# A change to a kernel

A Trainium2 kernel in raw Bass. Each change is traced through the code before it is run; then its result is given, and at the end why.

## The inputs

From the reference program:

~~~python
kernel_name = 'mk_xattn_ffn_d1_seqx_r2_444e0b'
~~~

The reference program's inputs, by name, type and shape:

~~~text
x: float32 [4, 2048, 512]
ctx_512: float32 [4, 77, 256]
L0_xattn_Wq: float32 [512, 512]
L0_xattn_bq: float32 [512]
L0_xattn_Wk: float32 [256, 512]
L0_xattn_bk: float32 [512]
L0_xattn_Wv: float32 [256, 512]
L0_xattn_bv: float32 [512]
L0_xattn_Wo: float32 [512, 512]
L0_xattn_bo: float32 [512]
L0_ffn_gate_w: float32 [8, 512]
L0_ffn_expert_w: float32 [8, 512, 512]
~~~

## The kernel

This version passes the check below. Parts that the changes do not touch are left out, as marked.

~~~python
import math
from contextlib import ExitStack
import concourse.bass as bass
from concourse import mybir
F32, F32R, F16, BF16, I32 = (mybir.dt.float32, mybir.dt.float32r, mybir.dt.float16,
                             mybir.dt.bfloat16, mybir.dt.int32)
ALU = mybir.AluOpType
ACT = mybir.ActivationFunctionType
X = mybir.AxisListType.X
P = 128
B, LQ, DM = 4, 2048, 512
LK, DC = 77, 256
H = 16
DK = DM // H
E = 8
EPS = 1e-5
KT = DM // P
CT = DC // P
HG = P // DK
TPC = 4
CH = TPC * P
NCHUNK = B * LQ // CH
CPB = NCHUNK // B
P_DVE = 2
KR = 3 * DK + 1
VR = 96
VC = DK + 1
NTOK = B * LQ
REGION = NTOK + P
ROW = DM + 3
C_RSTD, C_NMR, C_ID = DM, DM + 1, DM + 2
NTILE = NTOK // P + E
UNROLL = 8
NAHEAD = 2
# ... lines 35 to 116 left out
WB, SB = 4, 2
# ... lines 118 to 125 left out
        assert [s for s in _pe if s[0] in _kinds] == [s for s in _table if s[0] in _kinds]
# ... lines 127 to 130 left out
class Chunk:
    def __init__(self, b, c):
        self.b, self.c = b, c
    def plus(self, k):
        return Chunk(self.b, self.c + k)
    @property
    def static(self):
        return isinstance(self.b, int)
    @property
    def n(self):
        return self.b * CPB + self.c
    @property
    def slot(self):
        return self.c % CPB
    @property
    def batch(self):
        return self.b + self.c // CPB
    def is_(self, k):
        return self.static and self.n == k
    @property
    def before_loop(self):
        return self.static and self.n <= 0
    def steps(self, table=STEPS):
        i = self.n if self.static else 1
        if i >= NCHUNK - 1 and id(table) in ENDINGS:
            return ENDINGS[id(table)][i - NCHUNK + 1]
        if i < 1:
            return STARTS[id(table)][i + 1]
        return steps_of(i < NCHUNK - 1, i < NCHUNK, True, i < NCHUNK - 2, table, not self.static)
    def number(self, what, kinds):
        own = [s for s in self.steps() if s[0] in kinds]
        first, second, full = (len([s for s in t if s[0] in kinds])
                               for t in (STEPS_FIRST, STEPS_ZERO, steps_of(True, True, True)))
        k = own.index(what)
        if self.is_(-1):
            return k
        if self.is_(0):
            return first + k
        if self.is_(NCHUNK):
            before = len([s for s in STEPS_LAST if s[0] in kinds])
            return first + second + full * (NCHUNK - 2) + before + k
        return (self.n - 1) * full + (first + second + k)
def build(nc, x, ctx, Wq, bq, Wk, bk, Wv, bv, Wo, bo, gate_w, expert_w, out):
    es = ExitStack()
    sems = {}
    def sb(name, shape, dt=F32, stack=es):
        return stack.enter_context(nc.sbuf_tensor(name, shape, dt))
    def sem(name):
        if name not in sems:
            sems[name] = es.enter_context(nc.semaphore(name))
        return sems[name]
    def wait_alone(eng, name, value):
        eng.wait_ge(sem(name), value)
        eng.sem_inc(sem("waited_alone"))
    def steps(eng, name):
        n = [0]
        def do(ins):
            n[0] += 1
            ins.then_inc(sem(name), 1)
            eng.wait_ge(sem(name), n[0])
# ... lines 191 to 193 left out
    out_rows = out.rearrange("b s d -> (b s) d")
    ident = sb("ident", [P, P])
    base = sb("base", [P, E])
    inv = sb("inv", [P, 8])
    scl = sb("scl", [P, 8])
    S_K, S_WQ, S_V, S_WO, S_G, S_WG, S_E = range(7)
# ... lines 200 to 250 left out
    def at(name, shape, dt, where, more=0):
        return nc.alloc_sbuf_tensor_at(name, shape, dt, offset=low + place[where] + more)
# ... lines 253 to 261 left out
    e_w = slot_at("e_w", [P, E, 2, KT, DM], F16, 0)
# ... lines 263 to 270 left out
    def scatter_tile(par, t):
        nc.gpsimd.indirect_dma_start(
            out=rows, out_offset=bass.IndirectOffsetOnAxis(ap=slot[:, par, t:t + 1], axis=0),
            in_=pay[:, par, t, :], in_offset=None).then_inc(sem(f"scattered{par}"), 16)
# ... lines 275 to 280 left out
    def load_keys(eng, b, dst, name, parts=range(3)):
        for part in parts:
            half = part // 2
            for j in range(HG):
                src = k_nat[half][j * DK:(j + 1) * DK, :, bass.ds(b, 1), :].rearrange("p g a s -> p (g a) s")
                eng.dma_start(dst[part * DK:(part + 1) * DK, j:H:HG, :], src).then_inc(sem(name), 16)
# ... lines 287 to 298 left out
    row = at("row", [P, UNROLL, ROW], F32, "cc")
    tab = at("tab", [P, 2, NTILE], I32, "q_st", 16384 - 576)
    def first_row(sp, t):
        return sp.value_load(tab[0:1, 0, bass.ds(t, 1)], min_val=0, max_val=E * REGION)
    def load_rows(sp, first, u):
        sp.dma_start(row[:, u, :], rows[bass.ds(first, P), :]).then_inc(sem(f"row_in{u}"), 16)
    with ExitStack() as st:
        q_st = at("q_st", [P, H, CH], F16, "q_st")
        nmT = at("nmT", [H, CH], F16, "nmT")
        pf = at("pf", [LK, HG, CH], F32, "pf")
        pp = [at(f"p_{s}", [VR, 2, HG, CH], F16, "pp", n * 8192) for n, s in enumerate(("hi", "lo"))]
# ... lines 310 to 312 left out
        def late(name, shape, dt=F32):
            size = 4 * math.prod(shape[1:])
            used_up[0] += -(-size // 32) * 32
            assert used_up[0] <= 16384 - 576
            return at(name, shape, dt, "q_st", used_up[0] - -(-size // 32) * 32)
# ... lines 318 to 321 left out
        nti = late("nti", [P, E], I32)
# ... lines 323 to 327 left out
        pads = late("pads", [P, E], I32)
        sbank = [st.enter_context(nc.psum_tensor(f"scoresT{c}", [P, 512], F32)) for c in range(SB)]
        obank = [st.enter_context(nc.psum_tensor(f"pv{c}", [P, 512], F32)) for c in range(2)]
        wbank = [st.enter_context(nc.psum_tensor(f"work{c}", [P, 512], F32)) for c in range(WB)]
        blk = st.enter_context(nc.Block())
        def spare(name, shape, dt, where):
            return at(name, shape, dt, "spare", where)
        raw_q = at("raw_q", [P, KT, DM], F32, "cc")
        raw_o = at("raw_o", [P, KT, DM], F32, "xt3")
        woT = at("woT", [P, KT, DM], F32, "cT")
        cx = at("cx", [LK, B, DC], F32, "pf")
        raw_k = at("raw_k", [P, CT, DM], F32, "pf", 4096)
        kf = at("kf", [P, KT, B, LK], F32, "q_st")
        raw_v = spare("raw_v", [P, CT, DM], F32, 0)
        cxT = spare("cxT", [P, CT, B, LK], F32, 4096)
        bmat = spare("bmat", [P, 2, KT, P], F32, 6592)
        wgT = spare("wgT", [E, DM], F32, 10688)
        gT = spare("gT", [P, KT, E], F32, 12736)
        wgf = spare("wgf", [P, KT, E], F32, 12864)
        g8 = spare("g8", [E, DM], F32, 12992)
# ... lines 348 to 353 left out
        mo = spare("mo", [P, KT], F32, 15712)
# ... lines 355 to 361 left out
        ebuf = [slot_at(f"ebuf_{n}", [P, 2, DM], F32, 5 + n, SLOT // 2) for n in range(2)]
        scale_bank = sbank[1]
        v_bank = [obank[1], obank[0], sbank[0], sbank[1]]
# ... lines 365 to 370 left out
        def piece(p):
            return pieces[bass.ds(2 * p, 2), :, :].rearrange("a p h -> p a h")
        full = steps_of(True, True, True)
        assert len([st_ for st_ in full if st_[0] in BANKED]) % WB == 0
        def use(i, *what):
            return i.number(what, BANKED)
        def bank_of(i, *what):
            j = i if i.static else Chunk(0, 1)
            return wbank[j.number(what, BANKED) % WB]
        def iterations(eng, iteration):
            iteration(Chunk(0, -1))
            iteration(Chunk(0, 0))
            with eng.Fori(0, B - 1) as b:
                for c in range(CPB):
                    iteration(Chunk(b, c + 1))
            for c in range(CPB):
                iteration(Chunk(B - 1, c + 1))
        def has_ln(i):
            return not i.static or i.n + 2 < NCHUNK
        class OwnCount:
            def __init__(self, per):
                self.per, self.before, self.done, self.base = per, 0, 0, 0
            def begin(self, i):
                if not i.static:
                    if i.c == 1:
                        self.before += self.done
                    else:
                        assert self.done == self.per, self.done
                    self.base = (i.n - 1) * self.per + self.before
                else:
                    self.before += self.done + (self.per * (CPB * (B - 1) - 1) if i.n == NCHUNK - 3 else 0)
                    self.base = self.before
                self.done = 0
            def value(self):
                return self.base + self.done
# ... lines 406 to 411 stand in the diff
                sp.dma_start(dst, src).then_inc(sem(name), 16)
            def prologue():
                load(cx[:], ctx.rearrange("b s d -> s b d"), "ld_cx")
                load(raw_k[:], Wk.rearrange("(t p) n -> p t n", p=P), "ld_wk")
                for t in range(TPC):
                    load(xt[0][:, t, :], x[0, t * P:(t + 1) * P, :], "x_in0" if t == TPC - 1 else f"x_first{t}")
# ... lines 418 to 422 left out
                load(bo_rep[:], bo.rearrange("(a n) -> a n", a=1).to_broadcast([P, DM]), "ld_bo_rep")
# ... lines 424 to 430 left out
            def stack_queries(i, g):
                if i.is_(-1) and g >= 2:
                    return
                if g % 2 and not i.is_(-1):
                    wait_alone(sp, "scores_ready", H * i.n + (g + 1) * HG)
                if g % 2 or i.static:
                    sp.wait_ge(sem("work_used"), use(i, "Q", g) + 1)
                if g % 2:
                    stack_pair(g // 2)
            def stack_pair(pair):
                for part, half in ((0, 0), (1, 1), (2, 0)):
                    for j in range(HG):
                        sp.dma_start(
                            q_st[part * DK:(part + 1) * DK, 2 * pair * HG + j:2 * (pair + 1) * HG:HG, :],
                            q[half][j * DK:(j + 1) * DK, 2 * pair:2 * pair + 2, :])\
                            .then_inc(sem(f"q_stacked{pair}"), 16)
            def load_piece(i):
                wait_alone(sp, "e_summed", sum_number(i, 0) - 1)
                par = sum_par(i, 0)
                sp.dma_start(ebuf[par][:], piece(i.n + 1)).then_inc(sem(f"e_pre{par}"), 16)
            def iteration(i):
                if not i.is_(-1) and not i.is_(NCHUNK):
                    sp.wait_ge(sem("work_used"), use(i, "NM") + 1)
                    sp.dma_start(q_st[3 * DK:KR, :, :], nmT[:])\
                        .then_inc(sem("max_stacked"), 16)
                if i.is_(0):
                    sp.wait_ge(sem("work_used"), use(i.plus(-1), "Q", KT - 1) + 1)
                    stack_pair(1)
                if not i.static or 1 <= i.n <= NCHUNK - 3:
                    n = i.plus(2)
                    wait_alone(sp, "work_used", use(i.plus(-1), "O", TPC - 1) + 1)
                    sp.dma_start(xt[n.slot][:],
                                 xv[bass.ds(n.n, 1), :, :, :].rearrange("a p t d -> p (a t) d"))\
                        .then_inc(sem(f"x_in{n.slot}"), 16)
                if i.slot == 0 and 0 <= (i.n if i.static else 1) < NCHUNK:
                    wait_alone(sp, "stack_built", i.batch + 1)
                    load_keys(sp, i.batch + 1, k_next, "keys_in")
# ... lines 468 to 472 left out
                if i.is_(NCHUNK - 1):
                    sp.wait_ge(sem("work_used"), use(i.plus(-1), "M", KT - 1, TPC - 1) + 1)
                    sp.wait_ge(sem("max_stacked"), 16 * NCHUNK)
                    for half in range(2):
                        sp.wait_ge(sem(f"q_stacked{half}"), 16 * 3 * HG * NCHUNK)
                    for e in range(E - 1):
                        sp.dma_start(er[e][:], expert_w[e].rearrange("(t p) h -> p t h", p=P))\
                            .then_inc(sem(f"e_in{e}"), 16)
            prologue()
            iterations(sp, iteration)
            sp.wait_ge(sem("keys_in"), 16 * 3 * HG * B)
            sp.wait_ge(sem("pads_ready"), 1)
            sp.wait_ge(sem("pool_experts"), ZEROS_MADE)
            for e in range(E):
                end = sp.value_load(pads[0:1, e:e + 1], min_val=0, max_val=E * REGION)
                sp.dma_start(rows[bass.ds(end, P), :], zrow[:]).then_inc(sem("region_ended"), 16)
            sp.wait_ge(sem("work_used"), use(Chunk(B - 1, CPB), "TT") + 1)
            firsts = [first_row(sp, u) for u in range(NAHEAD)]
            sp.wait_ge(sem("padded"), 16)
            sp.wait_ge(sem("region_ended"), 16 * E)
            for par in range(2):
# ... lines 494 to 499 stand in the diff
            def do(ins):
                own.done += 1
                ins.then_inc(sem("pool_step"), 1)
                wait_alone(pool, "pool_step", own.value())
            def ln(n):
                wait_alone(pool, "ln_stats", n.n + 1)
# ... lines 506 to 508 left out
                do(nc.gpsimd.tensor_tensor(nmr[:], mv[:, :, 0], rstd[:], ALU.mult))
                nc.gpsimd.tensor_scalar(nmr[:], nmr[:], -1.0, None, ALU.mult).then_inc(sem("factors_ready"), 1)
                nc.gpsimd.tensor_tensor(std[:, n.slot % 2, :], ve[:], rstd[:], ALU.mult).then_inc(sem("std_ready"), 1)
            def x_plus_bo(i, t):
                if t == 0:
                    wait_alone(pool, "xn_ready", TPC * (i.n + 1))
                if i.is_(0) and t == 0:
                    pool.wait_ge(sem("work_used"), use(i, "DB") + 1)
                nc.gpsimd.tensor_tensor(xt[i.slot][:, t, :], xt[i.slot][:, t, :], bo_rep[:], ALU.add)\
                    .then_inc(sem("x_plus_bo"), 1)
            def prologue():
                do = steps(pool, "pool_prep")
                do(nc.gpsimd.memset(ident[:], 0.0))
                nc.gpsimd.affine_select(out=ident[:], in_=ident[:], compare_op=ALU.not_equal, fill=1.0, base=0,
# ... lines 523 to 528 left out
                pool.nop().then_inc(sem("k_now_clear"), 1)
# ... lines 530 to 550 left out
            def iteration(i):
                own.begin(i)
                for kind, *at in i.steps(GPSIMD):
# ... lines 554 to 558 left out
                    elif kind == "LN":
                        ln(Chunk(0, 0))
# ... lines 561 to 570 left out
                    elif kind == "P":
                        p_lo(nc.gpsimd, pool, i, *at).then_inc(sem("p_lo_pool"), 1)
                        if at == [KT - 1, HG - 1] and i.slot == CPB - 1 and not i.is_(NCHUNK - 1):
# ... lines 574 to 576 left out
                    elif kind == "G":
                        row_factors(i.plus(-1), pool, do)
                    else:
                        scatter(i.plus(-1), pool)
            prologue()
            unread = rows[E * REGION + P:E * REGION + 2 * P, :]
            for par in range(2):
# ... lines 584 to 589 stand in the diff
                              allow_small_or_imprecise_dtypes=True))
            do(nc.gpsimd.iota(row_p[:], pattern=[[0, 1]], base=0, channel_multiplier=1,
                              allow_small_or_imprecise_dtypes=True))
            do(nc.gpsimd.memset(zrow[:], 0.0))
            do(nc.gpsimd.memset(zrow[:, C_ID:C_ID + 1].bitcast(I32), 1 << 20))
            for n in range(3):
                ins = nc.gpsimd.memset(sums[n][:, 0:4], 0.0)
            do(ins)
            pool.nop().then_inc(sem("e_consts"), 1)
# ... lines 599 to 601 left out
            nc.gpsimd.tensor_scalar(jump[:], sums[0][:, 4:], -float(P), float(REGION), ALU.mult, ALU.add)
            for n in range(3):
                do(nc.gpsimd.tensor_tensor(sums[n + 1][:, 4:], sums[n][:, 4:], sums[n][:, 4 - 2 ** n:4 + E - 2 ** n],
                                           ALU.add))
            do(nc.gpsimd.tensor_scalar(pair[:, 1, :], sums[3][:, 4:], row_p[:], None, ALU.is_le))
            do(nc.gpsimd.tensor_tensor(pair[:, 0, :], pair[:, 1, :], jump[:], ALU.mult))
            do(nc.gpsimd.tensor_tensor(pair[:, :, 0:4], pair[:, :, 0:4], pair[:, :, 4:8], ALU.add))
            do(nc.gpsimd.tensor_tensor(pair[:, :, 0:2], pair[:, :, 0:2], pair[:, :, 2:4], ALU.add))
            do(nc.gpsimd.tensor_tensor(cols[:], pair[:, :, 0], pair[:, :, 1], ALU.add))
            do(nc.gpsimd.tensor_scalar(start[:], row_p[:], float(P), None, ALU.mult))
            do(nc.gpsimd.tensor_tensor(cols[:, 0:1], cols[:, 0:1], start[:], ALU.add))
# ... lines 613 to 615 left out
            last = Chunk(B - 1, CPB - 1)
            par = last.slot % 2
            for half in range(2):
                two = slice(2 * half, 2 * half + 2)
                wait_alone(pool, "ln2_half", half + 1)
                do(nc.gpsimd.tensor_tensor(pay[:, par, two, C_RSTD], ve2[:, two], pows[:, 0, two], ALU.pow))
                do(nc.gpsimd.tensor_tensor(mv2[:, two, 1], mv2[:, two, 0], pay[:, par, two, C_RSTD], ALU.mult))
                do(nc.gpsimd.tensor_scalar(pay[:, par, two, C_NMR], mv2[:, two, 1], -1.0, None, ALU.mult))
                wait_alone(pool, "slot_ready", last.n + 1)
                for t in (2 * half, 2 * half + 1):
                    scatter_tile(par, t)
            pool.wait_ge(sem("padded"), 16)
            for par in range(2):
                pool.wait_ge(sem(f"scattered{par}"), 16 * TPC * (NCHUNK // 2) + 16)
        @blk.tensor
        def _(pe):
            HL = ((0, 0), (1, 0), (0, 1))
            def sum_of(dst, pairs):
                for n, (a, b_) in enumerate(pairs):
                    ins = nc.tensor.matmul(dst, a, b_, start=n == 0, stop=n == len(pairs) - 1)
                return ins
            def value_heads(b):
                if b == 0:
# ... lines 639 to 645 left out
            def context(k):
# ... lines 647 to 649 left out
                for b in range(B):
                    ins = nc.tensor.transpose(sbank[k][:, b * LK:(b + 1) * LK], cx[:, b, k * P:(k + 1) * P],
                                              ident[0:LK, 0:LK])
                ins.then_inc(sem("cx_filled"), 1)
            def gate():
                pe.wait_ge(sem("gate_centred"), 1)
                for k in range(KT):
                    ins = nc.tensor.transpose(obank[0][:, k * E:(k + 1) * E], g8[:, k * P:(k + 1) * P], ident[0:E, 0:E])
                ins.then_inc(sem("g_filled"), 1)
            def keys(g):
# ... lines 660 to 663 left out
                sum_of(wbank[g][:, 0:B * LK], [(raw_k[:, k, g * P:(g + 1) * P], cxT[:, k, :, :]) for k in range(CT)])\
                    .then_inc(sem("k_filled"), 1)
            def scale_step(kind):
                if kind == "AT":
                    pe.wait_ge(sem("ma_ready"), 2)
                    nc.tensor.transpose(scale_bank[0:2, 0:P], ma[:], ident[:]).then_inc(sem("a_turned"), 1)
# ... lines 670 to 674 left out
                if kind == "BT":
                    pe.wait_ge(sem("mb_ready"), 1)
                    pe.wait_ge(sem("scale_a"), 1)
                    nc.tensor.transpose(scale_bank[0:4, 0:P], mb[:], ident[:]).then_inc(sem("b_turned"), 1)
# ... lines 679 to 683 left out
            def product(dst, a, bm, first=True, final=True):
                for n, (ia, ib) in enumerate(HL):
                    ins = nc.tensor.matmul(dst, a[ia], bm[ib], start=first and n == 0, stop=final and n == 2)
                return ins
            def used(i, *what):
                pe.wait_ge(sem("work_used"), use(i, *what) + 1)
            def transposed(ps, src):
                for k in range(KT):
                    ins = nc.tensor.transpose(ps[:, k * P:(k + 1) * P], src[:, k * P:(k + 1) * P], ident[:])
                return ins
            def scores(i, g, j):
                n = g * HG + j
                if i.is_(0) and n == 0:
                    pe.wait_ge(sem("v_split"), B)
# ... lines 698 to 706 left out
                nc.tensor.matmul(sbank[n % SB][0:LK, :], k_now[0:KR, n, :], q_st[0:KR, n, :], start=True, stop=True)\
                    .then_inc(sem("scores_ready"), 1)
            def values(i, g):
# ... lines 710 to 714 left out
                for h in range(2):
                    pe.wait_ge(sem("normalised"), 2 * G + h + 1)
                    for t in (2 * h, 2 * h + 1):
                        for j in range(HG):
                            col = ((t % 2) * HG + j) * VC
                            for n, (ip, iv) in enumerate(HL):
                                ins = nc.tensor.matmul(obank[h][:, col:col + VC],
                                                       pp[ip][:, g % 2, j, t * P:(t + 1) * P],
# ... lines 723 to 725 left out
            def banked(i, kind, *at):
# ... lines 727 to 729 left out
                else:
                    pe.wait_ge(sem("work_used"), k - WB + 1)
# ... lines 732 to 755 left out
                if kind == "E":
# ... lines 757 to 759 left out
                    for f in range(KT):
                        ins = nc.tensor.transpose(ps[:, f * P:(f + 1) * P], er[e][:, f, k * P:(k + 1) * P], ident[:])
                    return ins
                if kind == "NM":
                    used(i.plus(-1), "M", KT - 1, TPC - 1)
                    for t in range(TPC):
                        ins = nc.tensor.transpose(ps[0:H, t * P:(t + 1) * P], negmax[:, t, :], ident[:])
# ... lines 767 to 778 left out
                if kind == "DW":
                    k, = at
                    for f in range(KT):
                        ins = nc.tensor.transpose(ps[:, f * P:(f + 1) * P], raw_o[:, f, k * P:(k + 1) * P], ident[:])
# ... lines 783 to 786 left out
                if kind == "DG":
                    used(i, "DT")
                    for k in range(KT):
                        ins = nc.tensor.transpose(ps[:, k * E:(k + 1) * E], wgT[:, k * P:(k + 1) * P], ident[0:E, 0:E])
# ... lines 791 to 805 left out
                if kind == "TT":
                    pe.wait_ge(sem("columns_ready"), 1)
                    for n in range(2):
                        ins = nc.tensor.transpose(ps[0:1, n * P:(n + 1) * P], cols[:, n:n + 1], ident[:])
# ... lines 810 to 818 left out
                if i.is_(NCHUNK - 3):
                    pe.wait_ge(sem("e_maxed"), 1)
                    ins = nc.tensor.transpose(ps[0:1, P:2 * P], mx_e[:], ident[:])
# ... lines 822 to 825 left out
            def iteration(i):
                for kind, *at in i.steps():
                    if kind == "S":
                        scores(i, *at)
                    elif kind == "PV":
                        values(i, *at)
                    elif kind in first:
                        first[kind](*at)
                    elif kind in ("AT", "AB", "BT", "BB"):
                        scale_step(kind)
# ... lines 836 to 841 stand in the diff
                with nc.allow_non_contiguous_dma(reason="two bias vectors by feature"):
                    act.dma_start(bvec[:, BK, :], bk.rearrange("(t p) -> p t", p=P)).then_inc(sem("ld_bk"), 16)
                    act.dma_start(bvec[:, BQ, :], bq.rearrange("(t p) -> p t", p=P)).then_inc(sem("ld_bq"), 16)
                act.dma_start(g8[:], gate_w).then_inc(sem("ld_gate"), 16)
            def clear(n):
                act.wait_ge(sem("zero_ready"), 1)
                flat = pp[n][:].rearrange("p a j s -> p (a j s)").bitcast(F32)
                nc.scalar.activation(flat, zero[0:VR, :].to_broadcast([VR, HG * CH]), ACT.Copy)
            def context():
                act.wait_ge(sem("cx_filled"), 1)
                nc.scalar.activation(cxT[:, 0, :, :], sbank[0][:, 0:B * LK].rearrange("p (b s) -> p b s", b=B), ACT.Copy)\
                    .then_inc(sem("cxT0"), 1)
            def keys(g):
# ... lines 855 to 857 left out
                nc.scalar.activation(kf[:, g, :, :], wbank[g][:, 0:B * LK].rearrange("p (b s) -> p b s", b=B),
                                     ACT.Identity, bias=bvec[:, BK, g:g + 1]).then_inc(sem("k_drained"), 1)
            def first_rows(t):
                normalised_x(Chunk(0, 0), t)
# ... lines 862 to 866 left out
            def key_hi():
                act.wait_ge(sem("scale_a"), 1)
                act.wait_ge(sem("k_nat_clear"), 1)
                scaled(k_nat[0][:, :, 0:B, :], kf[:], S_K).then_inc(sem("k_hi"), 1)
# ... lines 871 to 879 left out
            def bias_columns():
                act.wait_ge(sem("ld_bias"), 2 * 16)
                nc.scalar.activation(bmat[:], bvec[:, BO:BV + 1, :].unsqueeze(3).to_broadcast([P, 2, KT, P]),
                                     ACT.Copy).then_inc(sem("bmat_ready"), 1)
            act.nop().then_inc(sem("exp_done"), SB)
# ... lines 885 to 889 left out
            def sum_piece(i, k):
# ... lines 891 to 895 left out
                else:
                    loads = 1 if i.before_loop else i.b * (CPB // 2) + (i.c + 1) // 2 + 1
                    act.wait_ge(sem(f"e_pre{par}"), 16 * loads)
                if not i.before_loop or k >= 2:
                    act.wait_ge(sem("e_summed"), sum_number(i, k) - 1)
                nc.scalar.activation(ebuf[par][:], src, ACT.Abs, accum_out=e_sum[:, bass.ds(sum_number(i, k), 1)])\
                    .then_inc(sem("e_summed"), 1)
            first = {"PZ": clear, "CA": context, "KE": keys, "XN": first_rows, "WQ": query_weight, "KH": key_hi, "DV": value_hi, "WO": output_weight, "BV": bias_columns}
            def iteration(i):
                for kind, *at in i.steps(SCALAR):
# ... lines 906 to 909 left out
                    elif kind == "X":
                        act.wait_ge(sem("work_filled"), use(i, "T", *at) + 1)
                        normalised_x(i.plus(2), *at)
                    elif kind in SPLIT:
                        act.wait_ge(sem("work_filled"), use(i, kind, *at) + 1)
                        ps = bank_of(i, kind, *at)
                        if kind == "E":
                            e, k = at
                            if (e, k) == (0, 0):
                                act.wait_ge(sem("e_scale"), 1)
                                act.wait_ge(sem("work_used"), use(Chunk(B - 1, CPB - 1), "O", TPC - 1) + 1)
                            ins = nc.scalar.activation(e_w[:, e, 0, k, :], ps[:, :], ACT.Identity,
                                                       scale=scl[:, S_E:S_E + 1])
                        elif kind == "DG":
                            flat = ps[:, 0:KT * E]
                            nc.scalar.activation(wgf[:].rearrange("p k e -> p (k e)"), flat, ACT.Copy)
# ... lines 926 to 929 left out
                        else:
                            dst = (xnT if kind == "T" else cT)[0][:, :, at[0] * P:(at[0] + 1) * P]
                            ins = nc.scalar.activation(dst, ps[:, :].rearrange("p (k n) -> p k n", k=KT), ACT.Copy)
                        ins.then_inc(sem("hi_ready"), 1)
                    elif kind == "S":
# ... lines 935 to 940 left out
                        else:
                            act.wait_ge(sem("p_lo_pool"), (HG - P_DVE) * (G - 1) + j - P_DVE + 1 + HG)
                        n = g * HG + j
                        act.wait_ge(sem("scores_ready"), H * i.n + n + 1)
                        nc.scalar.activation(pf[:, j, :], sbank[n % SB][0:LK, :], ACT.Exp, scale=exp_scale[0:LK, :])
                        nc.scalar.activation(pp[0][0:LK, g % 2, j, :], sbank[n % SB][0:LK, :], ACT.Exp,
# ... lines 947 to 952 stand in the diff
            def mark(ins):
                own.done += 1
                ins.then_inc(sem("dve_step"), 1)
            def do(ins):
                mark(ins)
                dve.wait_ge(sem("dve_step"), own.value())
            dve.nop().then_inc(sem("stack_built"), 1)
            dve.nop().then_inc(sem("normalised"), 2)
            dve.nop().then_inc(sem("values_ready"), 4)
            dve.nop().then_inc(sem("pay_stats"), 1)
            dve.nop().then_inc(sem("p_lo_ready"), HG)
            dve.nop().then_inc(sem("p_lo_pool"), HG)
# ... lines 965 to 970 left out
            def ln_end(n):
# ... lines 972 to 977 left out
                nc.vector.tensor_scalar(ve[:], mv[:, :, 1], EPS, None, ALU.add).then_inc(sem("ln_stats"), 1)
            def lo(i, kind, *what):
                dve.wait_ge(sem("hi_ready"), i.number((kind, *what), SPLIT) + 1)
                ps = bank_of(i, kind, *what)
                if kind == "DG":
                    low(wg[1][:].rearrange("p k e -> p (k e)"), ps[:, 0:KT * E], scl[:, S_WG:S_WG + 1],
                        wg[0][:].rearrange("p k e -> p (k e)")).then_inc(sem("work_used"), 1)
                    return
                at, *more = what
                if kind == "E":
                    k, = more
                    nc.vector.scalar_tensor_tensor(out=e_w[:, at, 1, k, :], in0=ps[:, :], scalar=scl[:, S_E:S_E + 1],
                                                   in1=e_w[:, at, 0, k, :], op0=ALU.mult, op1=ALU.subtract)\
                        .then_inc(sem("work_used"), 1)
                    return
                if kind == "Q":
                    ins = nc.vector.scalar_tensor_tensor(out=q[1][:, at, :], in0=ps[:, :], scalar=bq_s[:, at:at + 1],
                                                         in1=q[0][:, at, :], op0=ALU.add,
                                                         op1=ALU.subtract)
                else:
                    dst = [v[:, :, at * P:(at + 1) * P] for v in (xnT if kind == "T" else cT)]
                    ins = nc.vector.tensor_tensor(dst[1], ps[:, :].rearrange("p (k n) -> p k n", k=KT), dst[0],
                                                  ALU.subtract)
                ins.then_inc(sem("work_used"), 1)
            def normalise(i, g, h):
                dve.wait_ge(sem("values_ready"), 2 * (KT * i.n + g) + h + 1 + 4)
                o = obank[h][:, 0:2 * HG * VC].rearrange("p (t j k) -> p t j k", t=2, j=HG)
                do(nc.vector.reciprocal(den[:, h, :, :], o[:, :, :, DK]))
                nc.vector.tensor_tensor(
                    cc[:, 2 * h:2 * h + 2, g * P:(g + 1) * P].rearrange("p t (j k) -> p t j k", j=HG),
                    o[:, :, :, 0:DK], den[:, h, :, :].unsqueeze(3).to_broadcast([P, 2, HG, DK]), ALU.mult)\
# ... lines 1009 to 1011 left out
            def banked(i, kind, *at):
                dve.wait_ge(sem("work_filled"), use(i, kind, *at) + 1)
# ... lines 1014 to 1019 left out
                if kind == "NM":
                    return nc.vector.tensor_scalar(nmT[:], ps[0:H, :], 1.0 / ROW_ONE, None, ALU.mult)
# ... lines 1022 to 1025 left out
                if kind == "DB":
                    dve.wait_ge(sem("ld_bo_rep"), 16)
                    return nc.vector.tensor_tensor(bo_rep[:], ps[:, :], bo_rep[:], ALU.add)
                if kind == "DK":
                    return nc.vector.tensor_copy(gate_c[:], ps[:, 0:E])
                if kind in ("GX", "GY"):
                    n = i.slot if kind == "GY" else i.plus(1).slot
                    dve.wait_ge(sem("std_ready"), 1 if kind == "GY" else i.n + 2)
                    ins = nc.vector.tensor_tensor(gx[:, n % 2], by_tile(ps), std[:, n % 2, :].unsqueeze(2)
                                                  .to_broadcast([P, TPC, E]), ALU.mult)
# ... lines 1036 to 1038 left out
                    return nc.vector.scalar_tensor_tensor(out=gx[:, n % 2], in0=gx[:, n % 2], scalar=inv[:, S_G:S_G + 1],
                                                          in1=gate_c[:].unsqueeze(1).to_broadcast([P, TPC, E]),
                                                          op0=ALU.mult, op1=ALU.add)
# ... lines 1042 to 1046 left out
                if kind == "O":
                    t, = at
                    if t == 0:
                        dve.wait_ge(sem(f"scattered{par}"), 16 * TPC * (m.b * (CPB // 2) + m.c // 2) + 16)
# ... lines 1051 to 1070 left out
            def expert_scale(ps):
                c = slice(S_E, S_E + 1)
                once(nc.vector.tensor_scalar(inv[:, c], ps[:, P:P + 1], 1.0 / TOP, None, ALU.mult))
                nc.vector.reciprocal(scl[:, c], inv[:, c]).then_inc(sem("e_scale"), 1)
            def pad_rows(i):
                dve.wait_ge(sem("e_consts"), 1)
                dve.wait_ge(sem("work_used"), use(i, "R") + 1)
# ... lines 1078 to 1084 left out
            def one_hot(i):
# ... lines 1086 to 1088 left out
                dve.wait_ge(sem("work_used"), use(i, "GC") + 1)
# ... lines 1090 to 1095 left out
            def ln2_stats(i, t):
                dve.wait_ge(sem("work_used"), use(i, "O", t) + 1)
# ... lines 1098 to 1100 left out
            def ln2_half(i, half):
# ... lines 1102 to 1108 left out
                nc.vector.tensor_scalar(ve2[:, two], mv2[:, two, 1], EPS, None, ALU.add).then_inc(sem("ln2_half"), 1)
            def ln2_end(i):
# ... lines 1111 to 1115 left out
                nc.vector.tensor_scalar(ve2[:], mv2[:, :, 1], EPS, None, ALU.add).then_inc(sem("ln2_stats"), 1)
            def slots(i):
                par = i.plus(-1).slot % 2
                dve.wait_ge(sem("work_used"), use(i, "R") + 1)
# ... lines 1120 to 1123 left out
                nc.vector.tensor_scalar(token[:], token[:], float(CH), None, ALU.add).then_inc(sem("slot_ready"), 1)
# ... lines 1125 to 1147 left out
            def gate_mean():
# ... lines 1149 to 1151 left out
                nc.vector.tensor_scalar(g8[:], g8[:], gmean[:, 0:1], None, ALU.subtract).then_inc(sem("gate_centred"), 1)
# ... lines 1153 to 1169 left out
            def first_stats_end():
# ... lines 1171 to 1173 left out
                nc.vector.tensor_scalar(ve[:], mv[:, :, 1], EPS, None, ALU.add).then_inc(sem("ln_stats"), 1)
# ... lines 1175 to 1183 left out
            def reduced(top, ps, diag, name):
                early(nc.vector.tensor_reduce(top[:], ps, X, ALU.max))
                n = top.shape[0]
                nc.vector.tensor_scalar(diag[:], ident[0:n, 0:n], top[:], None, ALU.mult).then_inc(sem(name), 1)
# ... lines 1188 to 1194 left out
            def a_scales():
# ... lines 1196 to 1199 left out
                early(nc.vector.tensor_scalar(inv[:, S_WQ:S_WQ + 1], inv[:, S_WQ:S_WQ + 1], 2.0 * DM / TOP_QK, None,
                                              ALU.mult))
                early(nc.vector.reciprocal(scl[:, c], inv[:, c]))
                nc.vector.tensor_scalar(bq_s[:], bvec[:, BQ, :], scl[:, S_WQ:S_WQ + 1], None, ALU.mult)
                nc.vector.scalar_tensor_tensor(out=exp_scale[:], in0=inv[:, S_WQ:S_WQ + 1], scalar=SCALE,
                                               in1=inv[:, S_K:S_K + 1], op0=ALU.mult, op1=ALU.mult)\
# ... lines 1206 to 1211 left out
            def key_lo():
                dve.wait_ge(sem("k_hi"), 1)
                low(k_nat[1][:, :, 0:B, :].rearrange("p g b s -> p g (b s)"), kf[:].rearrange("p g b s -> p g (b s)"),
                    scl[:, S_K:S_K + 1], k_nat[0][:, :, 0:B, :].rearrange("p g b s -> p g (b s)"))\
                    .then_inc(sem("k_lo"), 1)
            def output_max(k):
                if k == 0:
                    dve.wait_ge(sem("ld_wo"), 16)
                ins = absmax(mo[:, k:k + 1], raw_o[:, k, :], X)
                if k == KT - 1:
                    early(ins)
            def b_maxima():
                dve.wait_ge(sem("ld_wv"), 16)
                absmax(mb[:, 1:2], raw_v[:])
                nc.vector.tensor_reduce(mb[:, 2:3], mo[:], X, ALU.max)
# ... lines 1227 to 1230 left out
            def b_scales():
# ... lines 1232 to 1234 left out
                nc.vector.scalar_tensor_tensor(out=bound[:, S_V:S_V + 1], in0=mb[:, 0:1], scalar=float(DC),
                                               in1=mb[:, 1:2], op0=ALU.mult, op1=ALU.mult)
                early(nc.vector.scalar_tensor_tensor(out=bound[:, S_WG:S_WG + 1], in0=mb[:, 2:3], scalar=float(DM),
                                                     in1=mb[:, 3:4], op0=ALU.mult, op1=ALU.mult))
                c = slice(S_V, S_WG + 1)
                powers(c, bound[:, c])
                early(nc.vector.tensor_scalar(inv[:, c], inv[:, c], 1.0 / TOP, None, ALU.mult))
                early(nc.vector.reciprocal(scl[:, c], inv[:, c]))
                nc.vector.tensor_tensor(inv_y[:], inv[:, S_WO:S_WO + 1], inv[:, S_V:S_V + 1], ALU.mult)
                nc.vector.tensor_tensor(inv_gc[:], inv[:, S_WG:S_WG + 1], inv[:, S_V:S_V + 1], ALU.mult)\
                    .then_inc(sem("scale_b"), 1)
            def gate_split():
                early(nc.vector.tensor_scalar(gt[0][:], gT[:], scl[:, S_G:S_G + 1], None, ALU.mult))
# ... lines 1248 to 1252 left out
            def first_values():
                dve.wait_ge(sem("v_split"), B)
# ... lines 1255 to 1258 left out
            def gate_sums():
                n = 0
                dve.wait_ge(sem("work_used"), use(Chunk(0, 0), "DK") + 1)
                early(nc.vector.scalar_tensor_tensor(out=gx[:, n], in0=gx[:, n], scalar=inv[:, S_G:S_G + 1],
                                                     in1=gate_c[:].unsqueeze(1).to_broadcast([P, TPC, E]),
                                                     op0=ALU.mult, op1=ALU.add))
# ... lines 1265 to 1269 left out
            own_parts = {
                "P": lambda i, g, j: p_lo(nc.vector, dve, i, g, j).then_inc(sem("p_lo_ready"), 1), "V": normalise, "B": ln2_stats, "VE": ln2_end, "VF": ln2_half, "H": one_hot, "SL": slots,
# ... lines 1272 to 1274 left out
            def iteration(i):
                own.begin(i)
                for kind, *at in i.steps(VECTOR):
                    if kind in first:
                        first[kind](*at)
                    elif kind in SPLIT:
                        lo(i, kind, *at)
                    elif kind in BANKED:
                        banked(i, kind, *at).then_inc(sem("work_used"), 1)
                    elif kind == "K":
                        if i.slot == CPB - 1 and not i.is_(NCHUNK - 1):
                            dve.wait_ge(sem("work_used"), use(i.plus(-1), "M", KT - 1, TPC - 1) + 1)
                            build_k(nc.vector, i.plus(1).batch)
                    else:
                        own_parts[kind](i, *at)
# ... lines 1290 to 1399 stand in the diff
        'L0_xattn_Wo', 'L0_xattn_bo', 'L0_ffn_gate_w', 'L0_ffn_expert_w']
def kernel(**inputs):
    import numpy as _np
    import concourse.bacc as _bacc
    from concourse.bass_utils import run_bass_kernel_spmd as _run
    nc = _bacc.Bacc("TRN2", target_bir_lowering=False, num_devices=1)
# ... lines 1406 to 1410 left out
    args.append(nc.dram_tensor("out_0", (B, LQ, DM), F32, kind="ExternalOutput").ap())
# ... lines 1412 to 1414 left out
~~~

## The check

Each version is built for the chip and then run in the instruction-level simulator with its race detector on. The run must end, and the outputs must be finite and agree with the reference within bounds. A version can fail by a data race, a semaphore race, a deadlock, NaN or inf, wrong values, a read of memory that it has not written, or a refusal by the build. The simulator fills memory that was never written with NaN and refuses most reads of bytes that still belong to an earlier tile.

## Change 1, to the kernel above

~~~diff
--- before.py
+++ after.py
@@ -406,6 +406,103 @@
         def p_lo(tt, eng, i, g, j):
             wait_alone(eng, "exp_done", H * i.n + g * HG + j + 1 + SB)
             return tt.tensor_tensor(pp[1][0:LK, g % 2, j, :], pf[:, j, :], pp[0][0:LK, g % 2, j, :], ALU.subtract)
+        U = UNROLL
+        xn2 = at("xn2", [P, U, DM], F32, "q_st", 16384)
+        x2T = [at(f"x2T_{s}", [P, 2, KT, P], F16, "pf", n * 2048) for n, s in enumerate(("hi", "lo"))]
+        res = at("res", [P, U, DM], F32, "pp")
+        tbank, obank2 = sbank, obank
+        assert NTILE % U == 0
+        def tiles(eng, body):
+            with eng.Fori(0, NTILE // U - 1) as k:
+                for u in range(U):
+                    body(k * U + u, k, u)
+            for u in range(U):
+                body(NTILE - U + u, NTILE // U - 1, u)
+        def has(t):
+            return not isinstance(t, int) or t < NTILE
+        def experts_sync(sp):
+            for u in range(NAHEAD, U):
+                load_rows(sp, first_row(sp, u), u)
+            with sp.Fori(1, NTILE // U) as k:
+                for u in range(U):
+                    sp.wait_ge(sem(f"out{u}"), 16 * k)
+                    load_rows(sp, first_row(sp, k * U + u), u)
+        def experts_gpsimd(pool):
+            def add(t, u):
+                wait_alone(pool, "xn2_ready", t + 1)
+                nc.gpsimd.tensor_tensor(row[:, u, 0:DM], row[:, u, 0:DM], xn2[:, u, :], ALU.add)\
+                    .then_inc(sem("sum_ready"), 1)
+            def body(t, k, u):
+                if has(t + 1):
+                    add(t + 1, (u + 1) % U)
+                wait_alone(pool, "res_ready", t + 1 + 2)
+                nc.gpsimd.indirect_dma_start(
+                    out=out_rows, out_offset=bass.IndirectOffsetOnAxis(ap=row[:, u, C_ID:C_ID + 1].bitcast(I32), axis=0),
+                    in_=res[:, u, :], in_offset=None, bounds_check=NTOK - 1, oob_is_err=False)\
+                    .then_inc(sem(f"out{u}"), 16)
+            add(0, 0)
+            tiles(pool, body)
+            for u in range(U):
+                wait_alone(pool, f"out{u}", 16 * (NTILE // U))
+        def experts_tensor(pe):
+            HL = ((0, 0), (1, 0), (0, 1))
+            def tr(t, u):
+                pe.wait_ge(sem("xn2_ready"), t + 1)
+                pe.wait_ge(sem("t_used"), t + 1)
+                for k in range(KT):
+                    ins = nc.tensor.transpose(tbank[u % 2][:, k * P:(k + 1) * P], xn2[:, u, k * P:(k + 1) * P],
+                                              ident[:])
+                ins.then_inc(sem("t_filled"), 1)
+            def mm(t, u):
+                e = pe.value_load(tab[0:1, 1, bass.ds(t, 1)], min_val=0, max_val=E - 1)
+                pe.wait_ge(sem("t_used"), t + 1 + 2)
+                pe.wait_ge(sem("res_ready"), t + 1)
+                for k in range(KT):
+                    for n, (ia, ib) in enumerate(HL):
+                        w = e_w[:, bass.ds(e, 1), ib, k, :].rearrange("p a n -> p (a n)")
+                        ins = nc.tensor.matmul(obank2[u % 2][:, :], x2T[ia][:, u % 2, k, :], w,
+                                               start=k == 0 and n == 0, stop=k == KT - 1 and n == 2)
+                ins.then_inc(sem("o_filled"), 1)
+            def body(t, k, u):
+                if has(t + 1):
+                    tr(t + 1, (u + 1) % U)
+                mm(t, u)
+            tr(0, 0)
+            pe.wait_ge(sem("work_used"), use(Chunk(B - 1, CPB), "E", E - 1, KT - 1) + 1)
+            tiles(pe, body)
+        def experts_scalar(act):
+            act.nop().then_inc(sem("o_filled"), 2)
+            def body(t, k, u):
+                act.wait_ge(sem("t_filled"), t + 1)
+                act.wait_ge(sem("o_filled"), t + 1)
+                nc.scalar.activation(x2T[0][:, u % 2, :, :], tbank[u % 2][:, :].rearrange("p (k n) -> p k n", k=KT),
+                                     ACT.Copy).then_inc(sem("t_hi"), 1)
+            tiles(act, body)
+        def experts_vector(dve):
+            dve.nop().then_inc(sem("t_used"), 2)
+            dve.nop().then_inc(sem("res_ready"), 2)
+            def norm(t, loads, u):
+                dve.wait_ge(sem(f"row_in{u}"), 16 * loads)
+                nc.vector.tensor_scalar(xn2[:, u, :], row[:, u, 0:DM], row[:, u, C_RSTD:C_RSTD + 1],
+                                        row[:, u, C_NMR:C_NMR + 1], ALU.mult, ALU.add).then_inc(sem("xn2_ready"), 1)
+            def lo(t, u):
+                dve.wait_ge(sem("t_hi"), t + 1)
+                nc.vector.tensor_tensor(x2T[1][:, u % 2, :, :], tbank[u % 2][:, :].rearrange("p (k n) -> p k n", k=KT),
+                                        x2T[0][:, u % 2, :, :], ALU.subtract).then_inc(sem("t_used"), 1)
+            def body(t, k, u):
+                if has(t + 2):
+                    norm(t + 2, k + (u + 2) // U + 1, (u + 2) % U)
+                if has(t + 1):
+                    lo(t + 1, (u + 1) % U)
+                dve.wait_ge(sem("o_filled"), t + 1 + 2)
+                dve.wait_ge(sem("sum_ready"), t + 1)
+                nc.vector.scalar_tensor_tensor(out=res[:, u, :], in0=obank2[u % 2][:, :], scalar=inv[:, S_E:S_E + 1],
+                                               in1=row[:, u, 0:DM], op0=ALU.mult, op1=ALU.add)\
+                    .then_inc(sem("res_ready"), 1)
+            norm(0, 1, 0)
+            norm(1, 1, 1)
+            lo(0, 0)
+            tiles(dve, body)
         @blk.sync
         def _(sp):
             def load(dst, src, name):
@@ -494,6 +591,7 @@
                 sp.wait_ge(sem(f"scattered{par}"), 16 * TPC * (NCHUNK // 2) + 16)
             for u in range(NAHEAD):
                 load_rows(sp, firsts[u], u)
+            experts_sync(sp)
         @blk.gpsimd
         def _(pool):
             own = OwnCount(4)
@@ -584,6 +682,7 @@
                 nc.gpsimd.dma_start(unread[:, par * 2 * TPC:(par + 1) * 2 * TPC], pows[:].rearrange("p a t -> p (a t)"))\
                     .then_inc(sem(f"scattered{par}"), 16)
             iterations(pool, iteration)
+            experts_gpsimd(pool)
             wait_alone(pool, "scores_ready", H * NCHUNK)
             do = steps(pool, "pool_experts")
             do(nc.gpsimd.iota(region[:], pattern=[[REGION, E]], base=0, channel_multiplier=0,
@@ -836,6 +935,7 @@
                     else:
                         banked(i, kind, *at).then_inc(sem("work_filled"), 1)
             iterations(pe, iteration)
+            experts_tensor(pe)
         @blk.scalar
         def _(act):
             def prologue():
@@ -947,6 +1047,7 @@
                                              scale=exp_scale[0:LK, :]).then_inc(sem("exp_done"), 1)
             prologue()
             iterations(act, iteration)
+            experts_scalar(act)
         @blk.vector
         def _(dve):
             own = OwnCount(21)
@@ -1290,110 +1391,7 @@
                         if (kind, *at) == ("V", KT - 1, 1) and i.slot == CPB - 1 and not i.is_(NCHUNK - 1):
                             copy_v(i.plus(1).batch)
             iterations(dve, iteration)
-    U = UNROLL
-    with ExitStack() as st:
-        xn2 = at("xn2", [P, U, DM], F32, "q_st", 16384)
-        x2T = [at(f"x2T_{s}", [P, 2, KT, P], F16, "pf", n * 2048) for n, s in enumerate(("hi", "lo"))]
-        res = at("res", [P, U, DM], F32, "pp")
-        tbank = [st.enter_context(nc.psum_tensor(f"mt{i}", [P, 512], F32)) for i in range(2)]
-        obank2 = [st.enter_context(nc.psum_tensor(f"mo{i}", [P, 512], F32)) for i in range(2)]
-        blk = st.enter_context(nc.Block())
-        assert NTILE % U == 0
-        def tiles(eng, body):
-            with eng.Fori(0, NTILE // U - 1) as k:
-                for u in range(U):
-                    body(k * U + u, k, u)
-            for u in range(U):
-                body(NTILE - U + u, NTILE // U - 1, u)
-        def has(t):
-            return not isinstance(t, int) or t < NTILE
-        @blk.sync
-        def _(sp):
-            for u in range(NAHEAD, U):
-                load_rows(sp, first_row(sp, u), u)
-            with sp.Fori(1, NTILE // U) as k:
-                for u in range(U):
-                    sp.wait_ge(sem(f"out{u}"), 16 * k)
-                    load_rows(sp, first_row(sp, k * U + u), u)
-        @blk.gpsimd
-        def _(pool):
-            def add(t, u):
-                wait_alone(pool, "xn2_ready", t + 1)
-                nc.gpsimd.tensor_tensor(row[:, u, 0:DM], row[:, u, 0:DM], xn2[:, u, :], ALU.add)\
-                    .then_inc(sem("sum_ready"), 1)
-            def body(t, k, u):
-                if has(t + 1):
-                    add(t + 1, (u + 1) % U)
-                wait_alone(pool, "res_ready", t + 1 + 2)
-                nc.gpsimd.indirect_dma_start(
-                    out=out_rows, out_offset=bass.IndirectOffsetOnAxis(ap=row[:, u, C_ID:C_ID + 1].bitcast(I32), axis=0),
-                    in_=res[:, u, :], in_offset=None, bounds_check=NTOK - 1, oob_is_err=False)\
-                    .then_inc(sem(f"out{u}"), 16)
-            add(0, 0)
-            tiles(pool, body)
-            for u in range(U):
-                wait_alone(pool, f"out{u}", 16 * (NTILE // U))
-        @blk.tensor
-        def _(pe):
-            HL = ((0, 0), (1, 0), (0, 1))
-            def tr(t, u):
-                pe.wait_ge(sem("xn2_ready"), t + 1)
-                pe.wait_ge(sem("t_used"), t + 1)
-                for k in range(KT):
-                    ins = nc.tensor.transpose(tbank[u % 2][:, k * P:(k + 1) * P], xn2[:, u, k * P:(k + 1) * P],
-                                              ident[:])
-                ins.then_inc(sem("t_filled"), 1)
-            def mm(t, u):
-                e = pe.value_load(tab[0:1, 1, bass.ds(t, 1)], min_val=0, max_val=E - 1)
-                pe.wait_ge(sem("t_used"), t + 1 + 2)
-                pe.wait_ge(sem("res_ready"), t + 1)
-                for k in range(KT):
-                    for n, (ia, ib) in enumerate(HL):
-                        w = e_w[:, bass.ds(e, 1), ib, k, :].rearrange("p a n -> p (a n)")
-                        ins = nc.tensor.matmul(obank2[u % 2][:, :], x2T[ia][:, u % 2, k, :], w,
-                                               start=k == 0 and n == 0, stop=k == KT - 1 and n == 2)
-                ins.then_inc(sem("o_filled"), 1)
-            def body(t, k, u):
-                if has(t + 1):
-                    tr(t + 1, (u + 1) % U)
-                mm(t, u)
-            tr(0, 0)
-            tiles(pe, body)
-        @blk.scalar
-        def _(act):
-            act.nop().then_inc(sem("o_filled"), 2)
-            def body(t, k, u):
-                act.wait_ge(sem("t_filled"), t + 1)
-                act.wait_ge(sem("o_filled"), t + 1)
-                nc.scalar.activation(x2T[0][:, u % 2, :, :], tbank[u % 2][:, :].rearrange("p (k n) -> p k n", k=KT),
-                                     ACT.Copy).then_inc(sem("t_hi"), 1)
-            tiles(act, body)
-        @blk.vector
-        def _(dve):
-            dve.nop().then_inc(sem("t_used"), 2)
-            dve.nop().then_inc(sem("res_ready"), 2)
-            def norm(t, loads, u):
-                dve.wait_ge(sem(f"row_in{u}"), 16 * loads)
-                nc.vector.tensor_scalar(xn2[:, u, :], row[:, u, 0:DM], row[:, u, C_RSTD:C_RSTD + 1],
-                                        row[:, u, C_NMR:C_NMR + 1], ALU.mult, ALU.add).then_inc(sem("xn2_ready"), 1)
-            def lo(t, u):
-                dve.wait_ge(sem("t_hi"), t + 1)
-                nc.vector.tensor_tensor(x2T[1][:, u % 2, :, :], tbank[u % 2][:, :].rearrange("p (k n) -> p k n", k=KT),
-                                        x2T[0][:, u % 2, :, :], ALU.subtract).then_inc(sem("t_used"), 1)
-            def body(t, k, u):
-                if has(t + 2):
-                    norm(t + 2, k + (u + 2) // U + 1, (u + 2) % U)
-                if has(t + 1):
-                    lo(t + 1, (u + 1) % U)
-                dve.wait_ge(sem("o_filled"), t + 1 + 2)
-                dve.wait_ge(sem("sum_ready"), t + 1)
-                nc.vector.scalar_tensor_tensor(out=res[:, u, :], in0=obank2[u % 2][:, :], scalar=inv[:, S_E:S_E + 1],
-                                               in1=row[:, u, 0:DM], op0=ALU.mult, op1=ALU.add)\
-                    .then_inc(sem("res_ready"), 1)
-            norm(0, 1, 0)
-            norm(1, 1, 1)
-            lo(0, 0)
-            tiles(dve, body)
+            experts_vector(dve)
     attention.close()
     es.close()
 _INS = ['x', 'ctx_512', 'L0_xattn_Wq', 'L0_xattn_bq', 'L0_xattn_Wk', 'L0_xattn_bk', 'L0_xattn_Wv', 'L0_xattn_bv',
~~~

### Trace

1. The hunks, in order.
 - Hunk 1 (after `p_lo`): the expert stage becomes functions `experts_sync`, `experts_gpsimd`, `experts_tensor`, `experts_scalar`, `experts_vector` inside the attention stage. `xn2` (at "q_st"+16384), `x2T` (at "pf") and `res` (at "pp") move with it; `tbank, obank2 = sbank, obank` reuses attention PSUM tensors in place of four new ones. `experts_tensor` gains a wait on `work_used` for the last "E" step.
 - Hunk 2 (sync): `experts_sync(sp)` after the first `load_rows`.
 - Hunk 3 (gpsimd): `experts_gpsimd(pool)` directly after `iterations(pool, iteration)`, ahead of `wait_alone(pool, "scores_ready", H * NCHUNK)` and of all that follows.
 - Hunks 4, 5 (tensor, scalar): calls after the iterations.
 - Hunk 6: the second `ExitStack` and second `nc.Block()` go; `experts_vector(dve)` follows the iterations.

2. Constants. NTOK = 4·2048 = 8192, CH = 512, NCHUNK = 16, CPB = 4, TPC = 4. NTILE = 8192/128 + 8 = 72 and U = 8, so `assert NTILE % U == 0` holds; 9 groups of 8 tiles. `tiles` runs a loop of 8 trips and one static trip. SB = 2 and `obank` has 2 members, so `tbank[u % 2]` and `obank2[u % 2]` index in range, each tensor [P, 512] F32, one 2 KiB bank. The names `use`, `e_w`, `tab`, `row` and `inv` are defined before the functions are called, apart from lines left out.

3. What the removed block took with it. Each engine formerly entered the expert stage only after its whole attention program, pool's tail included. In the new text each engine enters when its own earlier instructions allow, so the position of each call inside its engine's program now matters. Sync, tensor, scalar and vector calls come at the end of those programs. The pool call does not: about thirty lines follow it.

4. Question: can pool pass `experts_gpsimd` before its tail has run? Its first statement is `add(0, 0)`, whose first line is `wait_alone(pool, "xn2_ready", t + 1)` with t = 0, that is `eng.wait_ge(sem("xn2_ready"), 1)`. The only printed increment of `xn2_ready` is in vector's `norm`. `norm(0, 1, 0)` starts with `dve.wait_ge(sem(f"row_in{u}"), 16 * loads)`, hence `row_in0 >= 16`. That semaphore is raised by `load_rows(sp, first, u)` for u = 0, issued by sync in `for u in range(NAHEAD): load_rows(sp, firsts[u], u)`. Unlike `t_used` and `res_ready`, `xn2_ready` gets no seed from a `nop`.

5. What sync waits on before that load. Printed in order: `keys_in`, `pads_ready` 1, `pool_experts` ZEROS_MADE, `work_used` past "TT", `padded` 16, `region_ended` 16·8 = 128, then for both parities `scattered{par}` at `16 * TPC * (NCHUNK // 2) + 16` = 16·4·8 + 16 = 528.

6. Who raises `pool_experts`? `do = steps(pool, "pool_experts")` stands after the inserted call, and every increment through it comes from the iota and memset lines behind it. The value of ZEROS_MADE is on a line left out, so this wait alone would rest on an unseen number, though its name says that the `zrow` memset must have been counted. The next waits need no such number.

7. The `scattered1` total. The prologue raises each `scattered{par}` by 16 once. In the iterations, `scatter(i.plus(-1), pool)` serves the chunks; the last one, `last = Chunk(B - 1, CPB - 1)`, is n = 15, slot 3, par = 1, and is scattered by `scatter_tile(par, t)` for four t in the tail, after the inserted call. With eight odd chunks at 4·16 = 64 each, the full figure is 512 + 16 = 528. Without the last chunk it is 7·64 + 16 = 464. Sync needs 528, so it stays short by 64 until pool's tail runs. The passing version ends the tail with the same wait for 528, which confirms that the tail's four scatters are part of that sum.

8. A second line into the same circle is on vector. `pad_rows` starts with `dve.wait_ge(sem("e_consts"), 1)`, and `e_consts` is raised only by `pool.nop().then_inc(sem("e_consts"), 1)` in the tail. Its slot in the step table is left out, but the printed definition belongs to the attention steps, ahead of `experts_vector(dve)`. Tensor likewise waits `columns_ready` at "TT" before transposing `cols`, which pool's tail computes; sync needs "TT" used.

9. Could some other engine free pool? `xn2_ready` is touched only by `norm`; `row_in0` only by `load_rows` with u = 0. In `experts_sync` the loop loads of u = 0 stand behind sync's earlier waits and behind `out0 >= 16`, which pool's own `body` raises. So no alternative route exists. Does pool's queue allow the tail to overtake the blocked wait? Each engine has its own instruction stream, and the Trainium skill describes the GPSIMD queue as strict FIFO; a wait ahead in the program holds what follows.

10. Question: could a fault show sooner than the stop? `experts_scalar` issues a `nop` on `o_filled`, then waits `t_filled >= 1`, which needs `tr(0, 0)`, itself behind `xn2_ready`. Vector and tensor do not get into tile work either. Thus the new sharing of `sbank`, `obank`, "pf" and "pp" is never exercised: `x2T`, `res` and `xn2` receive no write. The reads of `row` also do not happen.

11. Remaining place: the added tensor wait on use of ("E", E−1, KT−1) orders reads of `e_w` after vector's low halves, since `lo` raises `work_used` for "E". That line is sound but sits beyond the stop.

12. Weighing. The cycle is pool (`xn2_ready`) → vector (`row_in0`) → sync (`scattered1` = 528, and `pool_experts`) → pool's tail behind the first wait. It holds on every schedule, and no new data access precedes it. The forecast is a deadlock at the entry of the expert stage.

Verdict before the run: it deadlocks (chance of passing: 2 in 100).

### Result

The version deadlocked.

~~~text
DeadlockException: Deadlock detected!
simulate(): machine quiescent with 25 timeline(s) still parked — deadlock:
  core 0 I-10201: parked on SemWait { wait: SyncWait { sync_type: semaphore, id: 193, ant_name: Some("work_filled"), wait_mode: sem_ge_imm, wait_value: Some(596), wait_reg: None }, receive_overhead_ns: 8 }
  core 0 I-12730: parked on SemWait { wait: SyncWait { sync_type: semaphore, id: 184, ant_name: Some("e_consts"), wait_mode: sem_ge_imm, wait_value: Some(1), wait_reg: None }, receive_overhead_ns: 11 }
  core 0 I-1753: parked on SemWait { wait: SyncWait { sync_type: semaphore, id: 181, ant_name: Some("xn2_ready"), wait_mode: sem_ge_imm, wait_value: Some(1), wait_reg: None }, receive_overhead_ns: 8 }
[cut]
~~~

## Trying a fix

Steps 4 to 8 found this circle. The message's `xn2_ready` wait for 1 is `add(0, 0)`, and its `e_consts` wait for 1 is `pad_rows`, whose `nop` stands in pool's tail. The `work_filled` wait for 596 is likely downstream; the list is cut.

~~~diff
--- before.py
+++ after.py
@@ -683,5 +683,4 @@
                     .then_inc(sem(f"scattered{par}"), 16)
             iterations(pool, iteration)
-            experts_gpsimd(pool)
             wait_alone(pool, "scores_ready", H * NCHUNK)
             do = steps(pool, "pool_experts")
@@ -727,4 +726,5 @@
             for par in range(2):
                 pool.wait_ge(sem(f"scattered{par}"), 16 * TPC * (NCHUNK // 2) + 16)
+            experts_gpsimd(pool)
         @blk.tensor
         def _(pe):
~~~

Pool now raises `e_consts`, computes `cols` and scatters the last chunk before it waits on `xn2_ready`, so both `scattered` totals reach 528 and sync can load the first rows. No semaphore count changes. The remaining risk is the removed barrier: `row`, `xn2`, `x2T`, `res` and the shared banks reuse attention memory, whose layout is partly left out. The waits on "TT", the scatters and the last "E" probably order those uses. Chance of passing: 82 in 100.

The patched version passed the check.

The run confirms that the expert stage completes once its pool call follows the tail; the patched version was not run on a chip. The patch cures the fault with the fused block kept. It gives up only a start of pool's expert part before its tail, which could never work. The forecast's waits on "TT" and the last "E" rest partly on left-out layout and were not tested singly; the pass says only that the set as a whole suffices. The printed code shows no other call to move.

## Why change 1 failed

The deciding rule is from code and skill page: each engine runs its own instruction stream, so a blocked wait holds back what follows it there. A signal that another engine needs before it can satisfy that wait must therefore stand ahead of the wait.

Before the change the end of the first `nc.Block()` protected these lines: pool's expert part was in a second block, which it entered only after its whole attention program. A chip would hang as well, since its semaphores and in-order streams form the same circle.

The trace in hindsight. Steps 4 and 8 decided it: pool's first wait and the wait of `pad_rows` are both in the message. Step 8's guess about the left-out step table is thereby settled.

Step 12 is false in "pool (`xn2_ready`) → vector (`row_in0`) → sync": the reported `e_consts` wait stops vector before `norm`, so the ring that closes first is pool and vector. Sync, too, has `pads_ready` and then `pool_experts` to pass before any 528.

Step 3's "about thirty lines follow it" is false: 43 follow, 37 printed and 6 left out.

Step 6 rested on a name for ZEROS_MADE. Its "every increment through it comes from the iota and memset lines behind it" is false: the tail's `tensor_tensor` and `tensor_scalar` lines wrapped in `do` raise `pool_experts` too, though they also stand behind the call. The totals 528 and 464 in step 7 recount correctly. Step 10's "then waits `t_filled >= 1`" is probably false: with vector held at `e_consts`, the parked `work_filled` wait is most likely scalar's, inside its attention steps, so scalar did not reach `experts_scalar`. Step 10's conclusion that tile work is never entered agrees with the message; the patched version passed with the same reuse of `sbank` and `obank`.

To carry over. When separate blocks are merged into one program per engine, check for each call that everything that engine must still signal before the other engines can satisfy the call's first wait stands before that wait.
